# A change to a kernel

A Trainium2 kernel in raw Bass. Each change is traced through the code before it is run; then its result is given, and at the end why.

## The kernel

This version passes the check below. Parts that the changes do not touch are left out, as marked.

~~~python
from contextlib import ExitStack
import concourse.bass as bass
from concourse import mybir
P = 128
S_LEN, D = 2048, 256
HEADS, DH = 16, 16
CH = 64
KD = D // P
TILES = S_LEN // P
GROUPS = TILES // 2
NE, TOPK, FI = 16, 4, 176
FH = FI // 2
SH_I = 2 * FI
# ... lines 14 to 21 stand in the diff
STEPS = (S_LEN * TOPK + NE * (P - 1)) // P
ONE_V = 2 * DH
VC = ONE_V + 1
WIDE = 3
# ... lines 26 to 29 left out
W_GU, W_DN = KD * 2 * FI, 2 * D
TB_PAD, TB_COL = 10, 25
# ... lines 32 to 38 stand in the diff
I32 = mybir.dt.int32
ALU = mybir.AluOpType
ACT = mybir.ActivationFunctionType
AX = mybir.AxisListType
def plain(eng):
    eng.nop(nofuse=True)
def for_tiles(eng, body):
    for t in range(4):
        body(t, t, t // 2, 0)
    with eng.Fori(1, TILES // 4 - 1) as i:
        for t in range(4):
            body(4 * i + t, t, 2 * i + t // 2, i)
    last = TILES // 4 - 1
    for t in range(4):
        body(4 * last + t, t, 2 * last + t // 2, last)
# ... lines 54 to 61 left out
def runs(n, low, high=None):
    return not isinstance(n, int) or (n >= low and (high is None or n <= high))
class Chain:
    def __init__(self, eng, sem, base):
        self.eng, self.sem, self.base, self.k = eng, sem, base, 0
# ... lines 67 to 70 left out
    def wait(self, is_plain=False):
# ... lines 72 to 74 left out
def three(eng, out, pairs):
    for i, (l_hi, l_lo, r_hi, r_lo) in enumerate(pairs):
        for j, (a, b) in enumerate(((l_hi, r_hi), (l_lo, r_hi), (l_hi, r_lo))):
            mm = eng.matmul(out, a, b, start=(i + j == 0), stop=(i == len(pairs) - 1 and j == 2))
    return mm
def inverse_std(eng, ch, mv, nw, rs, nm):
# ... lines 81 to 83 left out
    for i in range(3):
        ch.mark(eng.scalar_tensor_tensor(out=a, in0=y, scalar=-0.5, in1=y, op0=ALU.mult, op1=ALU.mult)).wait()
        ch.mark(eng.tensor_tensor(b, a, v, ALU.mult)).wait()
# ... lines 87 to 104 stand in the diff
                               T["h2"][:, t, :], None).then_inc(T["disp"][t], 16)
def project_qkv(nc, A, T, ctx, own):
    def sb(name, shape, dt=F32):
        return ctx.enter_context(nc.sbuf_tensor(name, shape, dt))
    def pb(name, shape):
        return ctx.enter_context(nc.psum_tensor(name, shape, F32))
    def sem(name):
# ... lines 112 to 118 stand in the diff
    def lent(*shape):
        at, size = lent_used[0], shape[0] * shape[1] * (shape[2] if len(shape) > 2 else 1)
        lent_used[0] = at + size
        flat = T["lent"][:, at:at + size]
        return flat.rearrange("p (a b) -> p a b", a=shape[0]) if len(shape) == 2 else \
            flat.rearrange("p (a b c) -> p a b c", a=shape[0], b=shape[1])
# ... lines 125 to 131 left out
    w_raw = lent(KD, 4 * D)
    w_hl = sb("w_hl", [P, KD, 2, 3 * D], F32R)
# ... lines 134 to 140 stand in the diff
    ln_nw = sb("ln_nw", [P, 4, 2])
    ln_rs = sb("ln_rs", [P, 2])
# ... lines 143 to 146 left out
    hT = sb("hT", [P, 2, KD, 2, 2, WIN], F32R)
    q_ev = sb("q_ev", [P, 2, 2, 2 * P], F32R)
    k_ev = sb("k_ev", [P, 2, 2, 2 * WIN], F32R)
    TH = [pb(f"TH{i}", [P, 512]) for i in range(2)]
    QB = [pb(f"QB{i}", [P, 512]) for i in range(4)]
    VB = [pb(f"VB{i}", [P, 512]) for i in range(2)]
    c_ld, wm_ld, w_ld, k_ld, e_ld = sem("c_ld"), sems("wm_ld", 2), sem("w_ld"), sem("k_ld"), sem("e_ld")
# ... lines 154 to 160 stand in the diff
    qk_mm, qk_hi, qk_lo, qk_st, qk0_ld = [sem(x) for x in ("qk_mm", "qk_hi", "qk_lo", "qk_st", "qk0_ld")]
    v_mm, v_ev = sem("v_mm"), sem("v_ev")
    block = ctx.enter_context(nc.Block())
    x_t = A["x"].rearrange("(c n q) d -> n c q d", c=2, n=TILES)
    def for_groups(eng, body):
        body(0, 0, 0)
        with eng.Fori(0, GROUPS // 2 - 2) as i:
# ... lines 168 to 172 left out
    def _(eng):
        eng.dma_start(c_in[:, :], A["c"]).then_inc(c_ld, 16)
        def load_in(tiles, par):
            for j, n in enumerate(tiles):
                for c in range(2):
                    src = x_t[n, c] if not isinstance(n, int) or n >= 0 else (A["x"][0:CH, :], x_t[TILES - 1, 0])[c]
                    eng.dma_start(x_in[c * CH:(c + 1) * CH, par, j, :], src).then_inc(xin_ld[par], 16)
        load_in((-1, -1), 1)
        eng.dma_start(wmod[:, :, 0:2 * D], A["wmod"][:, :, 0:2 * D]).then_inc(wm_ld[0], 16)
        load_in((0, 1), 0)
        eng.dma_start(ident[:, :], A["ident"]).then_inc(k_ld, 16)
# ... lines 184 to 196 stand in the diff
                plain(eng)
# ... lines 198 to 214 stand in the diff
        for j, w in enumerate(("wq", "wk", "wv", "wo")):
            eng.dma_start(w_raw[:, :, j * D:(j + 1) * D], A[w]).then_inc(w_ld, 16)
        eng.dma_start(wmod[:, :, 2 * D:6 * D], A["wmod"][:, :, 2 * D:6 * D]).then_inc(wm_ld[1], 16)
        eng.dma_start(r_raw[:, :, 0:NE], A["rg"]).then_inc(e_ld, 16)
        eng.dma_start(r_raw[:, :, NE:2 * NE], A["ru"]).then_inc(e_ld, 16)
        eng.dma_start(esc[:, 0, :], A["escale"].partition_broadcast(P)).then_inc(e_ld, 16)
        eng.dma_start(esc[:, 1, :], A["ebias"].partition_broadcast(P)).then_inc(e_ld, 16)
        eng.wait_ge(c_ld, 16)
        eng.activation(c_tmp[:, 0, :], c_in[:, :], ACT.Exp, scale=-1.0).then_inc(c_exp, 1)
        def normalise_x(g, par):
# ... lines 225 to 227 left out
            for j in range(2):
                eng.activation(xn[:, j, :], x_in[:, par, j, :], ACT.Identity, bias=ln_nm[:, j:j + 1],
                               scale=ln_rs[:, j:j + 1]).then_inc(ln1_act, 1)
# ... lines 231 to 246 left out
        def group(g, u, i):
# ... lines 248 to 256 left out
            for j in range(2):
                eng.wait_ge(v_mm, 2 * g + j + 1)
                plain(eng)
                eng.activation(VW[:, bass.ds(HEADS * (2 * g + j), HEADS), 0:2 * DH].rearrange("p h (w d) -> p w h d", w=2),
                               VB[j][:, :].rearrange("p (w h d) -> p w h d", w=2, h=HEADS), ACT.Copy).then_inc(v_ev, 1)
            if isinstance(g, int) and g == GROUPS - 3:
                eng.wait_ge(wo_dve, KD)
                eng.activation(wo_hl[:, :, 0, :], w_raw[:, :, 3 * D:4 * D], ACT.Copy).then_inc(wo_hi, 1)
# ... lines 265 to 280 stand in the diff
        def modulate(g):
            eng.wait_ge(ln1_act, 2 * g + 4)
            if runs(g, 0):
                eng.wait_ge(h1_ready, g + 1)
            eng.tensor_tensor(h_t[:, :, :], xn[:, :, :], mod[:, 1:2, :].broadcast_to([P, 2, D]), ALU.mult).then_inc(ln1_mod, 1)
# ... lines 286 to 288 left out
            eng.tensor_tensor(h[:, :, :], h_t[:, :, :], mod[:, 0:1, :].broadcast_to([P, 2, D]), ALU.add).then_inc(h1_ready, 1)
# ... lines 290 to 310 left out
    def _(eng):
# ... lines 312 to 353 left out
        eng.tensor_scalar(mod[:, 2, :], VB[0][:, D:2 * D], 1.0, None, ALU.mult).then_inc(mod_cp, 1)
        eng.tensor_scalar(mod[:, 3, :], VB[1][:, 0:D], 1.0, None, ALU.add).then_inc(mod_cp, 1)
# ... lines 356 to 363 left out
                                     in1=g_tmp[:, 0, :], op0=ALU.add, op1=ALU.mult).then_inc(gate_dve, 2)
        def constants_and_out_weights():
# ... lines 366 to 372 stand in the diff
            for i in range(2):
                eng.tensor_copy(MM[i][0:MASKS, :].rearrange("p (h x) -> p h x", h=HEADS),
                                mk_raw[0:MASKS, 1:2, :].broadcast_to([MASKS, HEADS, P])).then_inc(cst, 1)
            eng.memset(VW[:, 0:TILES * HEADS, ONE_V:VC], 1.0).then_inc(cst, 1)
            eng.memset(VW[:, TILES * HEADS:, :], 0.0).then_inc(cst, 1)
# ... lines 378 to 397 left out
    def _(eng):
        def modulation(b, bank):
            for k in range(KD):
                mm = eng.matmul(bank[:, :], c_col[:, k, :], wmod[:, k, 2 * D * b:2 * D * (b + 1)], start=(k == 0),
                                stop=(k == KD - 1))
            mm.then_inc(mod_mm, 1)
        def transpose_h(g, par, tiles):
# ... lines 405 to 407 left out
            for j in tiles:
                for k in range(KD):
                    o = (2 * j + k) * P
                    mm = eng.transpose(TH[par][:, o:o + P], h[:, j, k * P:(k + 1) * P], ident[:, :])
            mm.then_inc(th1_mm, 1)
        eng.wait_ge(c_col_done, 2)
        eng.wait_ge(wm_ld[0], 16)
        modulation(0, QB[0])
# ... lines 416 to 422 stand in the diff
        eng.wait_ge(mod_cp, 2)
        def group(g, u, i):
            eng.wait_ge(hT_lo, 2 * g + 3)
            eng.wait_ge(carry, g + 1)
            for j in range(4):
                if runs(g, 1):
# ... lines 429 to 436 stand in the diff
                three(eng, dst, [(w_hl[:, k, 0, cols], w_hl[:, k, 1, cols], *src[k]) for k in range(KD)]).then_inc(qk_mm, 1)
            if runs(g, 0, GROUPS - 2):
                transpose_h(g + 1, 1 - u, (0, 1))
            for j in range(2):
# ... lines 441 to 446 left out
                for c in range(2):
                    mm = three(eng, VB[j][:, c * D:(c + 1) * D],
                               [(hT[:, u, k, 0, c, win], hT[:, u, k, 1, c, win], w_hl[:, k, 0, 2 * D:3 * D], w_hl[:, k, 1, 2 * D:3 * D])
                                for k in range(KD)])
                mm.then_inc(v_mm, 1)
        for_groups(eng, group)
def attention_and_routing(nc, A, T, ctx, own):
    def sb(name, shape, dt=F32):
        return ctx.enter_context(nc.sbuf_tensor(name, shape, dt))
    def pb(name, shape):
        return ctx.enter_context(nc.psum_tensor(name, shape, F32))
    def sem(name):
# ... lines 459 to 466 stand in the diff
    ln_mv = sb("ln2_mv", [P, 1, 2])
    ln_nw = sb("ln2_nw", [P, 4, 1])
    ln_rs = sb("ln2_rs", [P, 1])
    ln_nm = sb("ln2_nm", [P, 1])
    neg_m = sb("neg_m", [P, 2, HEADS])
    mT = sb("mT", [HEADS, 2, P], F32R)
# ... lines 473 to 485 left out
    ohw = sb("ohw", [P, 2, TOPK, NE])
    ohs = sb("ohs", [P, 2, TOPK, NE])
# ... lines 488 to 490 left out
    h2, slot_u, disp = T["h2"], T["slot_u"], T["disp"]
    X, Y = pb("X", [P, 512]), pb("Y", [P, 512])
# ... lines 493 to 499 stand in the diff
    to_mm, oT_hi, oT_lo, out_mm = sem("to_mm"), sem("oT_hi"), sem("oT_lo"), sem("out_mm")
    ln2_dve, ln2_act, ln2_mod, h2_ready = [sem(x) for x in ("ln2_dve", "ln2_act", "ln2_mod", "h2_ready")]
    th2_mm, h2T_hi, h2T_lo = sem("th2_mm"), sem("h2T_hi"), sem("h2T_lo")
    x1_st, h2_st = sems("x1_st", 4), sems("h2_st", 4)
    r_mm, r_act, r_dve, rank_mm, p_dve = [sem(x) for x in ("r_mm", "r_act", "r_dve", "rank_mm", "p_dve")]
    cnt_mm, cnt_cp = sem("cnt_mm"), sem("cnt_cp")
# ... lines 506 to 509 left out
    def _(eng):
# ... lines 511 to 519 left out
        def put_max(n, p2):
            eng.wait_ge(mt_cp, n + 1)
            plain(eng)
            if runs(n, 2):
                eng.wait_ge(st_mm, 4 * n - 4)
            eng.dma_start(MM[p2][MASKS:MASKS + 1, :].bitcast(F32).rearrange("o (h x) -> o h x", h=HEADS),
                          mT[:, p2, :].bitcast(F32)).then_inc(mm_ld[p2], 16)
        def keep_x1(n, t):
            eng.wait_ge(ln2_dve, L2_OPS * n + 1)
            plain(eng)
            eng.dma_start(T["x1_scr"][n], x1[:, t, :]).then_inc(x1_st[t], 16)
        def keep_h2(n, t):
# ... lines 532 to 544 stand in the diff
            if runs(n, 2):
                keep_h2(n - 2, (t - 2) % 4)
            if runs(n, 1):
                keep_x1(n - 1, (t - 1) % 4)
            if isinstance(n, int) and n < 4:
                for x in range(FIRST // 4 * n, FIRST // 4 * (n + 1)):
                    eng.dma_start(T["gu_first"][:, x], A["egu"][:, x]).then_inc(T["w_first"], 16)
                    eng.dma_start(T["dn_first"][:, x], A["ed"][:, x]).then_inc(T["w_first"], 16)
# ... lines 553 to 562 left out
    def _(eng):
# ... lines 564 to 571 left out
        def normalise_x1(m, tm):
# ... lines 573 to 575 left out
            eng.activation(xn2[:, :], x1[:, tm, :], ACT.Identity, bias=ln_nm[:, 0:1],
                           scale=ln_rs[:, 0:1]).then_inc(ln2_act, 1)
        def h2_hi(m, tm):
            eng.wait_ge(th2_mm, m + 1)
            eng.activation(h2T[:, tm, 0, :, :], X[:, 0:D].rearrange("p (k x) -> p k x", k=KD), ACT.Copy).then_inc(h2T_hi, 1)
        def router_exp(g, part):
            if part == 0:
# ... lines 583 to 585 left out
                    eng.wait_ge(r_dve, R_OPS * g)
                eng.activation(rt[:, 0, :, :], v[:, :, 0, :], ACT.Exp, scale=-1.0).then_inc(r_act, 1)
# ... lines 588 to 593 stand in the diff
                eng.wait_ge(st_mm, 4 * n + q + 1)
                if runs(n, 1):
                    eng.wait_ge(pv_mm, 4 * n + q - 3)
# ... lines 597 to 602 stand in the diff
                    max_out(n + 1, e + t % 2, (t + 1) % 2)
                if q == 2 and t % 2 == 0 and runs(n, 4):
                    router_exp(e - 2, 1)
            if runs(n, 2):
                h2_hi(n - 2, (t - 2) % 4)
            if runs(n, 1):
                normalise_x1(n - 1, (t - 1) % 4)
# ... lines 610 to 616 left out
        router_exp(GROUPS - 1, 0)
        router_exp(GROUPS - 1, 1)
    @block.gpsimd
    def _(eng):
        for t in range(4):
# ... lines 622 to 627 stand in the diff
                eng.wait_ge(h2_ready, m)
            eng.tensor_tensor(h2t[:, :], xn2[:, :], mod[:, 3, :], ALU.mult).then_inc(ln2_mod, 1)
            eng.wait_ge(ln2_mod, m + 1)
            if runs(m, 4):
                eng.wait_ge(th2_mm, m - 2)
                eng.wait_ge(h2_st[tm], 16 * im + 16)
                eng.wait_ge(disp[tm], 16 * TOPK * im + 16)
            eng.tensor_tensor(h2[:, tm, :], h2t[:, :], mod[:, 2, :], ALU.add).then_inc(h2_ready, 1)
        def dispatch(g, t, par):
            eng.wait_ge(p_dve, P_OPS * g + 4)
# ... lines 638 to 643 stand in the diff
                modulate(n - 1, (t - 1) % 4, i if t else i - 1)
            if t % 2 == 1 and runs(n, 5):
                dispatch(e - 2, (t - 4) % 4, (t // 2) % 2)
        for_tiles(eng, tile)
        modulate(LAST, 3, TILES // 4 - 1)
        for j in range(2):
            dispatch(GROUPS - 2, (2 * (GROUPS - 2) + j) % 4, GROUPS % 2)
    @block.vector
    def _(eng):
# ... lines 653 to 756 left out
        def tile(n, t, e, i):
            m, tm, im, p2 = n - 1, (t - 1) % 4, i if t else i - 1, (t + 1) % 2
            if runs(n, 1):
                normalise(m)
            if runs(n, 0, TILES - 2):
                row_max(n + 1, p2, 0)
            if runs(n, 1):
                o_lo(m)
            if t % 2 == 0 and runs(n, 4):
                route_scores(e - 2)
            if runs(n, 0, TILES - 2):
                row_max(n + 1, p2, 1)
                row_max(n + 1, p2, 2)
            if t % 2 == 1 and runs(n, 5):
                place(e - 2, n - 5, (t // 2) % 2, [(t - 1, 64 * (i - 1)), (t, 64 * (i - 1))] if runs(n, 9) else None)
            if runs(n, 1):
                residual(m, tm, im)
            if runs(n, 0, TILES - 2):
                row_max(n + 1, p2, 3)
            if runs(n, 2):
                h2_lo(n - 2, (t - 2) % 4)
            if runs(n, 1):
                stats(m, tm)
            if t % 2 == 0 and runs(n, 4):
                route(e - 2, (t // 2) % 2)
# ... lines 782 to 792 left out
        route_scores(GROUPS - 1)
        route(GROUPS - 1, 1)
        place(GROUPS - 1, TILES - 2, 1, [(2, 64 * im), (3, 64 * im)])
        eng.wait_ge(cnt_mm, 1)
        eng.tensor_copy(T["count"][:, :], X[:, 0:NE]).then_inc(cnt_cp, 1)
    @block.tensor
# ... lines 799 to 823 stand in the diff
            eng.wait_ge(exp_done, 4 * n + q + 1)
            for hh in range(4):
                head = 4 * q + hh
                at = (head % 8) * VC
                mm = eng.matmul(O[:, head // 8, at:at + WIDE * VC], prob[:, q, hh * P:(hh + 1) * P],
                                VW[:, bass.ds(HEADS * n + head, WIDE), :].rearrange("p h x -> p (h x)"), start=True, stop=True)
            mm.then_inc(pv_mm, 1)
        def transpose_max(n, p2):
            eng.wait_ge(s_red, 4 * n + 4)
            eng.transpose(Y[0:HEADS, 0:P], neg_m[:, p2, :], ident[:, :]).then_inc(mt_mm, 1)
        def transpose_o(m):
            eng.wait_ge(nrm, 3 * m + 3)
            for k in range(KD):
                mm = eng.transpose(Y[:, k * P:(k + 1) * P], o_n[:, k * P:(k + 1) * P], ident[:, :])
# ... lines 838 to 842 left out
        def transpose_h2(m, tm):
            eng.wait_ge(h2_ready, m + 1)
            for k in range(KD):
                mm = eng.transpose(X[:, k * P:(k + 1) * P], h2[:, tm, k * P:(k + 1) * P], ident[:, :])
            mm.then_inc(th2_mm, 1)
        def router(g, t0):
            eng.wait_ge(h2T_lo, 2 * g + 2)
            for a in range(2):
                mm = three(eng, X[:, a * 2 * NE:(a + 1) * 2 * NE],
                           [(h2T[:, t0 + a, 0, k, :], h2T[:, t0 + a, 1, k, :], r_hl[:, k, 0, :], r_hl[:, k, 1, :])
                            for k in range(KD)])
            mm.then_inc(r_mm, 1)
        def ranks(g, par):
            eng.wait_ge(r_dve, R_OPS * g + R_OPS)
            for a in range(2):
# ... lines 858 to 875 stand in the diff
                transpose_o(m)
# ... lines 877 to 891 stand in the diff
                    eng.wait_ge(ln2_dve, L2_OPS * m + 1)
                transpose_max(n1, (t + 1) % 2)
            if runs(n, 2):
                if t % 2 == 0 and runs(n, 4):
                    eng.wait_ge(r_dve, R_OPS * (e - 2) + 5)
# ... lines 897 to 911 stand in the diff
        project_out(LAST)
        eng.wait_ge(r_dve, R_OPS * (GROUPS - 2) + 5)
        transpose_h2(LAST - 1, 2)
        eng.wait_ge(h2T_lo, LAST)
        ranks(GROUPS - 2, 0)
        eng.wait_ge(p_dve, P_OPS * (GROUPS - 2) + 1)
        transpose_h2(LAST, 3)
        router(GROUPS - 1, 2)
        eng.wait_ge(r_dve, R_OPS * (GROUPS - 1) + 5)
        ranks(GROUPS - 1, 1)
        eng.wait_ge(p_dve, P_OPS * (GROUPS - 1) + 1)
        eng.matmul(X[:, 0:NE], tri[:, 1, :], msum[:, 0, 0, :], start=True, stop=True).then_inc(cnt_mm, 1)
def experts_and_output(nc, A, T, out, ctx, own):
    def sb(name, shape, dt=F32):
        return ctx.enter_context(nc.sbuf_tensor(name, shape, dt))
    def pb(name, shape):
        return ctx.enter_context(nc.psum_tensor(name, shape, F32))
    def sem(name):
        return own.enter_context(nc.semaphore(name))
    def sems(name, n):
        return [sem(f"{name}{i}") for i in range(n)]
    ident, iota_e, pack, count, gb = T["ident"], T["iota_e"], T["pack"], T["count"], T["gb"]
    xs, ys = T["xs_scr"], T["ys_scr"]
# ... lines 935 to 954 left out
    g_idx = sb("g_idx", [P, TILES, TOPK], U32)
# ... lines 956 to 962 left out
    z_in = sb("z_in", [P, 2, D])
# ... lines 964 to 970 stand in the diff
    YP = [pb(f"YP{i}", [P, 512]) for i in range(2)]
    cst_ld, sh_ld, w_rest = sem("cst_ld"), sem("sh_ld"), sem("w_rest")
    tb, col_mm, step_tab, g_tab = sem("tb"), sem("col_mm"), sem("step_tab"), sem("g_tab")
    pad_st, pad_rest, sh_split = sem("pad_st"), sem("pad_rest"), sem("sh_split")
    first_hi, first_lo, w_split = sem("first_hi"), sem("first_lo"), sem("w_split")
    xs_ld = sems("xs_ld", 4)
    xt_mm, xT_hi2, xT_lo2 = sem("xt_mm"), sem("xT_hi2"), sem("xT_lo2")
    gu_mm, silu, gated = sem("gu_mm"), sem("silu"), sem("gated")
    ht_mm, aT_hi, aT_lo = sem("ht_mm"), sem("aT_hi"), sem("aT_lo")
# ... lines 980 to 986 stand in the diff
        with eng.Fori(0, count // 4) as i:
            for e in range(4):
                row = eng.value_load(pad_i[0:1, 0, bass.ds(stride * (4 * i + e) + start, 1)], min_val=0, max_val=NE * CAP)
                eng.dma_start(xs[bass.ds(row, P), :], T["zeros"][:, :]).then_inc(signal, 16)
    @block.sync
    def _(eng):
        eng.dma_start(steps_c[:, :], A["steps"]).then_inc(cst_ld, 16)
# ... lines 994 to 999 left out
        for t in (2, 3):
            eng.wait_ge(T["disp"][t], 16 * TOPK * (TILES // 4) + 16)
        def load_x(w, t):
            if runs(w, 4):
                eng.wait_ge(xt_mm, w - 3)
            row = eng.value_load(step_i[0:1, 0, bass.ds(w, 1)], min_val=0, max_val=NE * CAP)
            eng.dma_start(x_st[:, t, :], xs[bass.ds(row, P), :]).then_inc(xs_ld[t], 16)
        def store_y(w, t):
            eng.wait_ge(y_out, w + 1)
            plain(eng)
            eng.dma_start(ys[bass.ds(P * w, P), :], y_st[:, t, :]).then_inc(ys_st[t], 16)
# ... lines 1011 to 1024 stand in the diff
            eng.dma_start(x_st[:, t, :], T["h2_scr"][n]).then_inc(xs_ld[t], 16)
        for_steps(eng, step, NS)
        store_y(NS - 2, 2)
        store_y(NS - 1, 3)
        def load_x1(n, t):
# ... lines 1030 to 1032 left out
            eng.dma_start(x1_in[:, t % 2, :], T["x1_scr"][n]).then_inc(x1_ld[t % 2], 16)
# ... lines 1034 to 1039 left out
        def tile(n, t, e, i):
            if runs(n, 0, TILES - 5):
                load_h2(n + 4, t)
            load_x1(n, t)
            if runs(n, 2):
                store_out(n - 2, (t - 2) % 4)
# ... lines 1046 to 1065 left out
        def a_hi(w, p2, k, counts=1):
# ... lines 1067 to 1093 left out
        def tile(n, t, e, i):
            w, p2 = NS + n, t % 2
            eng.wait_ge(gu_mm, w + 1)
            eng.wait_ge(gated, w - 1)
            eng.activation(g_act[:, p2, :], GU[0][:, 0:SH_I], ACT.Silu).then_inc(silu, 1)
            if runs(n, 0, TILES - 3):
                x_hi(w + 2, p2)
            eng.wait_ge(y_mm, w - 2)
            a_hi(w - 1, 1 - p2, 4 if runs(n, 1) else 2)
# ... lines 1103 to 1106 left out
    def _(eng):
# ... lines 1108 to 1120 left out
        eng.nop(nofuse=True).then_inc(w_split, 1)
# ... lines 1122 to 1144 left out
        c2.mark(eng.tensor_tensor(sdn_hl[:, :, 1, :], sdn_raw[:, :, :], sdn_hl[:, :, 0, :].bitcast(F32), ALU.subtract))
        assert c2.k == SH_OPS
# ... lines 1147 to 1163 stand in the diff
        def row(i):
            return tab[:, i, :]
        n_t, cum, before, shift, pads = row(0), row(1), row(2), row(3), row(4)
        eng.wait_ge(cst_ld, 16)
        j128, ringw, part = steps_c[:, 1:1 + NE], steps_c[:, 1 + NE:1 + 2 * NE], steps_c[:, 0:1]
        e_row, e_cap = iota_e[:, 0, :], iota_e[:, 1, :]
        def over(ap, outer):
            return (ap.unsqueeze(2) if outer else ap.unsqueeze(1)).broadcast_to([P, NE, NE])
        c.mark(eng.tensor_tensor(tab2[:, 0], over(count[:, :], True), over(j128, False), ALU.is_gt)).wait()
# ... lines 1173 to 1182 left out
        c.mark(eng.scalar_tensor_tensor(out=shift, in0=before, scalar=-float(P), in1=e_cap, op0=ALU.mult, op1=ALU.add))
# ... lines 1184 to 1190 left out
        c.mark(eng.scalar_tensor_tensor(out=col[:, 5:6], in0=part, scalar=float(P), in1=col[:, 4:5], op0=ALU.mult, op1=ALU.add))
# ... lines 1192 to 1264 left out
        def tile(n, t, e, i):
            w, p2 = NS + n, t % 2
            eng.wait_ge(silu, w + 1)
            eng.wait_ge(ht_mm, w - 1)
            eng.tensor_tensor(h_act[:, p2, :], GU[1][:, 0:SH_I], g_act[:, p2, :], ALU.mult).then_inc(gated, 1)
            if runs(n, 0, TILES - 3):
                x_lo(w + 2, p2)
            if isinstance(n, int) and n < 2:
                y_gate(w - 2, (t - 2) % 4, NS // 4 - 1)
            if runs(n, 3):
                finish_tile(n - 3, (t - 3) % 4, (4 * i + t - 3) // 2 if isinstance(i, int) else 2 * i + (t - 3) // 2,
                            i if t == 3 else i - 1)
            a_lo(w - 1, 1 - p2, 4 if runs(n, 1) else 2)
# ... lines 1278 to 1282 left out
    def _(eng):
        eng.wait_ge(tb, TB_COL)
        for a in range(2):
            mm = eng.matmul(YP[0][0:1, a * P:(a + 1) * P], pair[:, a:a + 1], ident[:, :], start=True, stop=True)
        mm.then_inc(col_mm, 1)
        eng.wait_ge(step_tab, 1)
        def transpose_x(w, t, count):
# ... lines 1290 to 1292 left out
            for k in range(KD):
                mm = eng.transpose(XT[t % 2][:, k * P:(k + 1) * P], x_st[:, t, k * P:(k + 1) * P], ident[:, :])
# ... lines 1295 to 1306 left out
        def transpose_a(w, t, tiles):
# ... lines 1308 to 1311 left out
            for k in range(tiles):
                mm = eng.transpose(HT[p2][0:FH, k * P:(k + 1) * P], h_act[:, p2, k * FH:(k + 1) * FH], ident[:, :])
# ... lines 1314 to 1355 left out
        def tile(n, t, e, i):
            w, p2 = NS + n, t % 2
            eng.wait_ge(xT_lo2, w + 1)
            eng.wait_ge(gated, w)
            for u in range(2):
                mm = three(eng, GU[u][:, 0:SH_I], [x_pairs(p2, k) + (sgu_hl[:, k, 0, u, :], sgu_hl[:, k, 1, u, :]) for k in range(KD)])
            mm.then_inc(gu_mm, 1)
            if runs(n, 0, TILES - 3):
                transpose_x(w + 2, (t + 2) % 4, NS // 4 + (i + 1) + (1 if t >= 2 else 0))
            if runs(n, 2):
                shared_down(n - 2, (t - 2) % 4)
            else:
                down(w - 2, (t - 2) % 4, load_entry(w - 2))
            transpose_a(w - 1, (t - 1) % 4, 4 if runs(n, 1) else 2)
        for_tiles(eng, tile)
        transpose_a(NS + TILES - 1, 3, 4)
        shared_down(TILES - 2, 2)
        shared_down(TILES - 1, 3)
# ... lines 1374 to 1381 stand in the diff
                            ("count", [P, NE]), ("zeros", [P, D]), ("h2", [P, 4, D])):
            T[name] = keep.enter_context(nc.sbuf_tensor(name, shape, F32))
        T["slot_u"] = keep.enter_context(nc.sbuf_tensor("slot_u", [P, 2, 2, TOPK], U32))
        T["disp"] = [keep.enter_context(nc.semaphore(f"disp{t}")) for t in range(4)]
        lent = keep.enter_context(nc.sbuf_tensor("lent", [P, FIRST * (W_GU + W_DN)], F32))
        T["w_first"] = keep.enter_context(nc.semaphore("w_first"))
        T["lent"] = lent
        T["gu_first"] = lent[:, 0:FIRST * W_GU].rearrange("p (e k x) -> p e k x", e=FIRST, k=KD)
        T["dn_first"] = lent[0:FH, FIRST * W_GU:FIRST * (W_GU + W_DN)].rearrange("p (e k x) -> p e k x", e=FIRST, k=2)
        with ExitStack() as shared:
# ... lines 1392 to 1400 stand in the diff
                project_qkv(nc, A, T, ctx, keep)
            with ExitStack() as ctx:
                attention_and_routing(nc, A, T, ctx, keep)
        with ExitStack() as ctx:
            experts_and_output(nc, A, T, out, ctx, keep)
def constants():
    import numpy as np
    q, r = np.arange(CH), np.arange(CH - 1)
    masks = np.zeros((MASKS + 1, 2, P), np.float32)
    masks[r, 0, r] = 1
    masks[CH - 1 + r, 0, CH + 1 + r] = 1
    masks[MASKS, 0, :] = 1
    hidden = np.concatenate([q[None, :] > r[:, None], q[None, :] <= r[:, None]], 0)
    masks[:MASKS, 1, :] = np.where(np.concatenate([hidden, hidden], 1), -BIG, 0.0)
# ... lines 1415 to 1436 stand in the diff
         "sgu": np.ascontiguousarray(np.stack([g["Sg"], g["Su"]]).reshape(2, SH_I, KD, P).transpose(3, 2, 0, 1)),
         "sd": cols(g["Sd"], FH)}
    return a | constants()
def kernel(**inputs):
    import numpy as np
# ... lines 1442 to 1445 left out
    A = {name[3:]: nc.dram_tensor(name, a.shape, mybir.dt.from_np(a.dtype), kind="ExternalInput").ap()
# ... lines 1447 to 1451 left out
~~~

## The check

Each version is built for the chip and then run in the instruction-level simulator with its race detector on. The run must end, and the outputs must be finite and agree with the reference within bounds. A version can fail by a data race, a semaphore race, a deadlock, NaN or inf, wrong values, a read of memory that it has not written, or a refusal by the build. The simulator fills memory that was never written with NaN and refuses most reads of bytes that still belong to an earlier tile. The race detector takes semaphore waits and drains, with what follows from them, as order. Queue order serves between TensorE's matmuls and transposes, except in the row-tile case below; on another engine it does not order a compute instruction's write after an earlier compute instruction's read, whatever the distance. It also counts as data races, when nothing orders them, two engines on one PSUM bank and 32-partition quadrant, reads included; two matmuls from different row tiles of one tiling mode into one bank and quadrant; and two Pool instructions in which different Q7 cores both read or both write the same 16 partitions, the cores being counted from each operand's start partition. A wait on an engine's compute instruction covers its earlier compute instructions. Most reads of SBUF or PSUM bytes last written under another tensor's name are refused, padding included.

## Change 1, to the kernel above

~~~diff
--- before.py
+++ after.py
@@ -14,8 +14,8 @@
 EPS = 1e-5
 SCALE = 1.0 / DH ** 0.5
 BIG = 2.0 ** 100
-ROWS = 3 * DH
-VALID = 2 * ROWS
+HALF = 2 * DH
+VALID = 3 * HALF
 MASKS = 2 * (CH - 1)
 WIN = 3 * CH
 CAP = S_LEN + P
@@ -32,7 +32,7 @@
 SH_OPS, FIN = 5, 1 + TOPK
 L1_OPS, L2_OPS = 16, 15
 R_OPS, P_OPS = 24, 5
-LD = 13 * 16
+LD = 3 * 16
 F32 = mybir.dt.float32
 F32R = mybir.dt.float32r
 U32 = mybir.dt.uint32
@@ -87,18 +87,15 @@
         to = rs[:, :] if i == 2 else y
         ch.mark(eng.scalar_tensor_tensor(out=to, in0=b, scalar=1.5, in1=y, op0=ALU.add, op1=ALU.mult)).wait()
     ch.mark(eng.scalar_tensor_tensor(out=nm[:, :], in0=mv[:, :, 0], scalar=-1.0, in1=rs[:, :], op0=ALU.mult, op1=ALU.mult))
-def load_stacked(eng, T, g, par, loaded, halves=(0, 1)):
-    Q2, K2 = T["Q2"][par], T["K2"][par]
-    for c in halves:
-        for r in range(3):
-            p0 = c * ROWS + r * DH
-            q_rows = T["q_scr"][g, r % 2].rearrange("m j (h d) (c x) -> c d (m j h) x", d=DH, c=2)
-            k_rows = T["k_scr"][g, r // 2].rearrange("m (h d) (c x) -> c d (m h) x", d=DH, c=2)
-            eng.dma_start(Q2[p0:p0 + DH].rearrange("p m j h x -> p (m j h) x")[:, :, c * CH:(c + 1) * CH].bitcast(F32),
-                          q_rows[c]).then_inc(loaded, 16)
-            eng.dma_start(K2[p0:p0 + DH, :, :].bitcast(F32), k_rows[c]).then_inc(loaded, 16)
-    if 1 in halves:
-        eng.dma_start(K2[VALID:VALID + 1, :, :].bitcast(F32), T["kv_scr"][g]).then_inc(loaded, 16)
+def load_queries(eng, T, g, loaded):
+    for r in range(3):
+        rows = T["q_scr"][g, r % 2].rearrange("m c (d h) x -> (c d) m (h x)", d=DH)
+        eng.dma_start(T["QC"][r * HALF:(r + 1) * HALF].rearrange("p (m h) j x -> p m (h j x)", m=2).bitcast(F32), rows).then_inc(loaded, 16)
+def load_keys(eng, T, g, par, m, loaded):
+    hs = slice(m * HEADS // 2, (m + 1) * HEADS // 2)
+    for r in range(3):
+        rows = T["k_scr"][g, r // 2, m].rearrange("c (d h) x -> (c d) (h x)", d=DH)
+        eng.dma_start(T["K2"][par][r * HALF:(r + 1) * HALF, hs, :].rearrange("p h x -> p (h x)").bitcast(F32), rows).then_inc(loaded, 16)
 def send_rows(eng, T, t, par):
     for k in range(TOPK):
         eng.indirect_dma_start(T["xs_scr"], bass.IndirectOffsetOnAxis(ap=T["slot_u"][:, par, t % 2, k:k + 1], axis=0),
@@ -112,7 +109,7 @@
         return own.enter_context(nc.semaphore(name))
     def sems(name, n):
         return [sem(f"{name}{i}") for i in range(n)]
-    ident, iota_e, mod, VW, Q2, K2, MM = [T[x] for x in ("ident", "iota_e", "mod", "VW", "Q2", "K2", "MM")]
+    ident, iota_e, mod, VW, K2, MM = [T[x] for x in ("ident", "iota_e", "mod", "VW", "K2", "MM")]
     mask_key, mask_qry, tri, r_hl, esc, wo_hl = [T[x] for x in ("mask_key", "mask_qry", "tri", "r_hl", "esc", "wo_hl")]
     q_scr, k_scr = T["q_scr"], T["k_scr"]
     lent_used = [0]
@@ -134,7 +131,6 @@
     r_raw = sb("r_raw", [P, KD, 2 * NE])
     mk_raw = sb("mk_raw", [MASKS + 1, 2, P])
     tri_raw = sb("tri_raw", [P, 2, P])
-    kval = sb("kval", [HEADS, 2, WIN], F32R)
     x_in = lent(2, 2, D)
     ln_st = sb("ln_st", [P, 2, 6])
     ln_mv = sb("ln_mv", [P, 2, 2])
@@ -154,7 +150,7 @@
     c_exp, c_dve, c_col_done = sem("c_exp"), sem("c_dve"), sem("c_col_done")
     mod_mm, mod_cp, gate_dve = sem("mod_mm"), sem("mod_cp"), sem("gate_dve")
     w_hi, w_lo, wo_dve, wo_hi, wo_lo, cst = [sem(x) for x in ("w_hi", "w_lo", "wo_dve", "wo_hi", "wo_lo", "cst")]
-    pre_pool, kv_st, z_set, z_st = sem("pre_pool"), sem("kv_st"), sem("z_set"), sem("z_st")
+    valid_set, z_set, z_st = sem("valid_set"), sem("z_set"), sem("z_st")
     xin_ld = sems("xin_ld", 2)
     ln1_dve, ln1_act, ln1_mod, h1_ready = [sem(x) for x in ("ln1_dve", "ln1_act", "ln1_mod", "h1_ready")]
     th1_mm, hT_hi, hT_lo, carry = sem("th1_mm"), sem("hT_hi"), sem("hT_lo"), sem("carry")
@@ -184,13 +180,11 @@
         eng.dma_start(tri_raw[:, :, :], A["tris"]).then_inc(k_ld, 16)
         eng.dma_start(mk_raw[:, :, :], A["masks"]).then_inc(k_ld, 16)
         eng.dma_start(iota_e[:, :, :], A["iotas"]).then_inc(k_ld, 16)
+        eng.dma_start(T["half"][:, :], A["halves"]).then_inc(k_ld, 16)
         eng.wait_ge(ln1_act, 2)
         load_in((2, 3), 1)
         eng.wait_ge(ln1_act, 4)
         load_in((4, 5), 0)
-        eng.wait_ge(pre_pool, 2)
-        for g in range(GROUPS):
-            eng.dma_start(T["kv_scr"][g], kval[:, 0 if g == 0 else 1, :].bitcast(F32)).then_inc(kv_st, 16)
         def group(g, u, i):
             if runs(g, 0, GROUPS - 4):
                 eng.wait_ge(ln1_act, 2 * g + 6)
@@ -198,17 +192,19 @@
                 load_in((2 * g + 6, 2 * g + 7), 1 - u)
             eng.wait_ge(qk_lo, 4 * g + 4)
             plain(eng)
-            eng.dma_start(q_scr[g].rearrange("l m j p x -> p (l m j) x"),
-                          q_ev[:, :, :, :].rearrange("p l m (j x) -> p (l m j) x", j=2).bitcast(F32)).then_inc(qk_st, 16)
-            eng.dma_start(k_scr[g].rearrange("l m p x -> p l m x"), k_ev[:, :, :, :].bitcast(F32)).then_inc(qk_st, 16)
+            eng.dma_start(q_scr[g].rearrange("l m c p x -> p (l m c) x"),
+                          q_ev[:, :, :, :].rearrange("p l m (c x) -> p (l m c) x", c=2).bitcast(F32)).then_inc(qk_st, 16)
+            eng.dma_start(k_scr[g].rearrange("l m c p x -> p (l m c) x"),
+                          k_ev[:, :, :, :].rearrange("p l m (c x) -> p (l m c) x", c=2).bitcast(F32)).then_inc(qk_st, 16)
             if isinstance(g, int) and g in (GROUPS - 3, GROUPS - 2):
-                eng.wait_ge(pre_pool, 6)
-                eng.wait_ge(kv_st, 16 * GROUPS)
                 eng.wait_ge(qk_st, 32 * g)
-                load_stacked(eng, T, 0, 0, qk0_ld, halves=(g - (GROUPS - 3),))
+                if g == GROUPS - 3:
+                    load_queries(eng, T, 0, qk0_ld)
+                for m in range(2):
+                    load_keys(eng, T, g - (GROUPS - 3), g - (GROUPS - 3), m, qk0_ld)
         for_groups(eng, group)
         eng.wait_ge(qk_st, 32 * GROUPS)
-        eng.wait_ge(qk0_ld, LD)
+        eng.wait_ge(qk0_ld, 5 * LD)
         eng.wait_ge(z_st, 16)
     @block.scalar
     def _(eng):
@@ -265,16 +261,11 @@
         for_groups(eng, group)
     @block.gpsimd
     def _(eng):
-        eng.memset(kval[:, :, :].bitcast(F32), 0.0).then_inc(pre_pool, 1)
-        eng.wait_ge(pre_pool, 1)
-        eng.memset(kval[:, 0, 0:CH].bitcast(F32), -BIG).then_inc(pre_pool, 1)
-        eng.wait_ge(pre_pool, 2)
         for i in range(2):
-            eng.memset(Q2[i][:, :, :, :, :].bitcast(F32), 0.0).then_inc(pre_pool, 1)
-        eng.wait_ge(pre_pool, 4)
-        for i in range(2):
-            eng.memset(Q2[i][VALID:VALID + 1, :, :, :, 0:CH].bitcast(F32), 1.0).then_inc(pre_pool, 1)
-        eng.wait_ge(pre_pool, 6)
+            eng.memset(K2[i][VALID:VALID + 1, :, :].bitcast(F32), 0.0).then_inc(valid_set, 1)
+        eng.wait_ge(valid_set, 2)
+        eng.memset(K2[0][VALID:VALID + 1, :, 0:CH].bitcast(F32), -BIG).then_inc(valid_set, 1)
+        eng.wait_ge(valid_set, 3)
         eng.memset(T["zeros"][:, :], 0.0).then_inc(z_set, 1)
         eng.wait_ge(z_set, 1)
         eng.dma_start(T["xs_scr"][NE * CAP:NE * CAP + P, :], T["zeros"][:, :]).then_inc(z_st, 16)
@@ -366,7 +357,7 @@
             eng.wait_ge(gate_dve, 5)
             for k in range(KD):
                 eng.tensor_tensor(w_raw[:, k, 3 * D:4 * D], w_raw[:, k, 3 * D:4 * D], gate_a[:, :], ALU.mult).then_inc(wo_dve, 1)
-            eng.wait_ge(k_ld, 64)
+            eng.wait_ge(k_ld, 80)
             eng.tensor_copy(mask_key[:, :], mk_raw[:, 0, :]).then_inc(cst, 1)
             eng.tensor_copy(mask_qry[:, :], mk_raw[0:MASKS, 1, :]).then_inc(cst, 1)
             eng.tensor_copy(tri[:, :, :], tri_raw[:, :, :]).then_inc(cst, 1)
@@ -416,7 +407,7 @@
         eng.wait_ge(wm_ld[1], 16)
         modulation(1, VB[0])
         modulation(2, VB[1])
-        eng.wait_ge(k_ld, 64)
+        eng.wait_ge(k_ld, 80)
         transpose_h(-1, 1, (1,))
         transpose_h(0, 0, (0, 1))
         eng.wait_ge(w_lo, 1)
@@ -429,8 +420,8 @@
                     eng.wait_ge(qk_lo, 4 * g + j - 3)
                 cols = slice((j // 2) * D + (j % 2) * P, (j // 2) * D + (j % 2) * P + P)
                 if j < 2:
-                    dst = QB[j][:, 0:2 * P].rearrange("p (t c x) -> p t c x", t=2, c=2)
-                    src = [[hT[:, u, k, hl, :, CH:WIN].rearrange("p c (t x) -> p t c x", t=2) for hl in range(2)] for k in range(KD)]
+                    dst = QB[j][:, 0:2 * P].rearrange("p (c x) -> p c x", c=2)
+                    src = [[hT[:, u, k, hl, :, CH:WIN] for hl in range(2)] for k in range(KD)]
                 else:
                     dst = QB[j][:, 0:2 * WIN]
                     src = [[hT[:, u, k, hl, :, :] for hl in range(2)] for k in range(KD)]
@@ -459,8 +450,10 @@
         return own.enter_context(nc.semaphore(name))
     def sems(name, n):
         return [sem(f"{name}{i}") for i in range(n)]
-    ident, iota_e, pack, mod, VW, Q2, K2, MM = [T[x] for x in ("ident", "iota_e", "pack", "mod", "VW", "Q2", "K2", "MM")]
+    ident, iota_e, pack, mod, VW, QC, K2, MM = [T[x] for x in ("ident", "iota_e", "pack", "mod", "VW", "QC", "K2", "MM")]
     mask_key, mask_qry, tri, r_hl, esc, wo_hl = [T[x] for x in ("mask_key", "mask_qry", "tri", "r_hl", "esc", "wo_hl")]
+    half = T["half"]
+    Q2 = [sb(f"Q2_{i}", [VALID + 1, HEADS, 2, CH], F32R) for i in range(4)]
     x_res = sb("x_res", [P, 4, D])
     x1 = sb("x1", [P, 4, D])
     ln_st = sb("ln2_st", [P, 6])
@@ -493,7 +486,8 @@
     SB = [pb(f"SB{i}", [P, 512]) for i in range(2)]
     TB = [pb(f"TB{i}", [P, 512]) for i in range(2)]
     O = pb("O", [P, 2, 512])
-    first, xres_ld, qk_ld = sem("first"), sems("xres_ld", 4), sem("qk_ld")
+    first, xres_ld = sem("first"), sems("xres_ld", 4)
+    q_ld, keys_ld, q_spread, ones_set, kv_zero = sem("q_ld"), sems("keys_ld", 2), sem("q_spread"), sem("ones_set"), sem("kv_zero")
     s_mm, s_red, mt_mm, mt_cp = sem("s_mm"), sem("s_red"), sem("mt_mm"), sem("mt_cp")
     mm_ld = sems("mm_ld", 2)
     st_mm, exp_done, pv_mm, nrm = sem("st_mm"), sem("exp_done"), sem("pv_mm"), sem("nrm")
@@ -532,13 +526,23 @@
             eng.wait_ge(h2_ready, n + 1)
             plain(eng)
             eng.dma_start(T["h2_scr"][n], h2[:, t, :]).then_inc(h2_st[t], 16)
+        def queries_in(g):
+            eng.wait_ge(q_spread, 4 * g)
+            if not isinstance(g, int):
+                plain(eng)
+            load_queries(eng, T, g, q_ld)
+        def keys_in(g, par, m):
+            eng.wait_ge(st_mm, 8 * g - 10 if m == 0 else 8 * g - 8)
+            plain(eng)
+            load_keys(eng, T, g, par, m, keys_ld[m])
+        queries_in(1)
         put_max(0, 0)
         def tile(n, t, e, i):
-            if t % 2 == 0 and runs(n, 0, TILES - 3):
-                if runs(n, 2):
-                    eng.wait_ge(st_mm, 4 * n)
-                    plain(eng)
-                load_stacked(eng, T, e + 1, (t // 2 + 1) % 2, qk_ld)
+            if t % 2 == 1 and runs(n, 0, TILES - 4):
+                queries_in(e + 2)
+                keys_in(e + 2, (t // 2) % 2, 0)
+            if t % 2 == 0 and runs(n, 2, TILES - 3):
+                keys_in(e + 1, (t // 2 + 1) % 2, 1)
             load_res(n, t)
             if runs(n, 0, TILES - 2):
                 put_max(n + 1, (t + 1) % 2)
@@ -588,6 +592,15 @@
             else:
                 eng.wait_ge(r_dve, R_OPS * g + 7)
                 eng.activation(rt[:, 6, :, :], rt[:, 5, :, :], ACT.Exp).then_inc(r_act, 1)
+        def spread(n, t, c, count):
+            if count is not None:
+                eng.wait_ge(q_ld, LD * count)
+            if runs(n, 4):
+                eng.wait_ge(st_mm, 4 * n - 12)
+            eng.activation(Q2[t][0:VALID, :, c, :], QC[:, :, t % 2, :], ACT.Copy, scale=half[0:VALID, c:c + 1]).then_inc(q_spread, 1)
+        for n in range(2):
+            for c in range(2):
+                spread(n, n, c, None)
         max_out(0, 0, 0)
         def tile(n, t, e, i):
             for q in range(4):
@@ -597,6 +610,8 @@
                 eng.activation(prob[:, q, :], TB[q % 2][:, :], ACT.Exp, scale=SCALE).then_inc(exp_done, 1)
                 if q == 0 and runs(n, 1):
                     o_hi(n - 1)
+                if q < 2 and runs(n, 0, TILES - 3):
+                    spread(n + 2, (t + 2) % 4, q, e + 1)
                 if q == 0 and t % 2 == 0 and runs(n, 4):
                     router_exp(e - 2, 0)
                 if q == 2 and runs(n, 0, TILES - 2):
@@ -622,6 +637,10 @@
             r = P // 4 * t
             eng.dma_start(T["xs_scr"][NE * CAP + r:NE * CAP + r + P // 4, :],
                           T["zeros"][r:r + P // 4, :]).then_inc(disp[t], 16)
+        for x in range(4):
+            eng.memset(Q2[x][VALID:VALID + 1, :, 1, :].bitcast(F32), 0.0).then_inc(ones_set, 1)
+            eng.memset(Q2[x][VALID:VALID + 1, :, 0, :].bitcast(F32), 1.0).then_inc(ones_set, 1)
+        eng.wait_ge(ones_set, 8)
         def modulate(m, tm, im):
             eng.wait_ge(ln2_act, m + 1)
             if runs(m, 1):
@@ -638,6 +657,11 @@
             plain(eng)
             send_rows(eng, T, t, par)
         def tile(n, t, e, i):
+            if isinstance(n, int) and n == 2:
+                eng.wait_ge(h2_ready, 1)
+                eng.wait_ge(st_mm, 8)
+                eng.memset(K2[0][VALID:VALID + 1, :, 0:CH].bitcast(F32), 0.0).then_inc(kv_zero, 1)
+                eng.wait_ge(kv_zero, 1)
             if t % 2 == 1 and runs(n, 5):
                 dispatch(e - 2, (t - 5) % 4, (t // 2) % 2)
             if runs(n, 1):
@@ -799,25 +823,27 @@
     def _(eng):
         def keys(par, head, j):
             return K2[par][:, head, CH * j:CH * (j + 2)]
-        def queries(par, head, j):
-            return Q2[par][:, head // 8, j, head % 8, :]
-        def scores(n, j, par, q):
+        def queries(t, head):
+            return Q2[t][:, head].rearrange("p c x -> p (c x)")
+        def scores(n, t, q):
+            j, par = t % 2, t // 2
             if runs(n, 1) or q >= 2:
                 eng.wait_ge(s_red, 4 * n + q - 1)
             bank = SB[q % 2]
             eng.matmul(bank[:, :].rearrange("p (h x) -> p h x", h=4), mask_qry[:, :],
                        mask_key[0:MASKS, :].unsqueeze(1).broadcast_to([MASKS, 4, P]), start=True, stop=True)
             for hh in range(4):
-                mm = eng.matmul(bank[:, hh * P:(hh + 1) * P], queries(par, 4 * q + hh, j), keys(par, 4 * q + hh, j),
+                mm = eng.matmul(bank[:, hh * P:(hh + 1) * P], queries(t, 4 * q + hh), keys(par, 4 * q + hh, j),
                                 start=False, stop=True, skip_group_check=True)
             mm.then_inc(s_mm, 1)
-        def scores_t(n, j, par, p2, q):
+        def scores_t(n, t, q):
+            j, par, p2 = t % 2, t // 2, t % 2
             if runs(n, 1) or q >= 2:
                 eng.wait_ge(exp_done, 4 * n + q - 1)
             bank = TB[q % 2]
             eng.matmul(bank[:, :], mask_key[:, :], MM[p2][:, 4 * P * q:4 * P * (q + 1)], start=True, stop=True)
             for hh in range(4):
-                mm = eng.matmul(bank[:, hh * P:(hh + 1) * P], keys(par, 4 * q + hh, j), queries(par, 4 * q + hh, j),
+                mm = eng.matmul(bank[:, hh * P:(hh + 1) * P], keys(par, 4 * q + hh, j), queries(t, 4 * q + hh),
                                 start=False, stop=True, skip_group_check=True)
             mm.then_inc(st_mm, 1)
         def weigh(n, q):
@@ -858,18 +884,21 @@
                 eng.matmul(X[:, a * NE:(a + 1) * NE], tri[:, 0, :], mask_e[:, par, a, :], start=True, stop=False)
                 mm = eng.matmul(X[:, a * NE:(a + 1) * NE], tri[:, 1, :], msum[:, par, a, :], start=False, stop=True)
             mm.then_inc(rank_mm, 1)
+        eng.wait_ge(ones_set, 8)
+        eng.wait_ge(q_spread, 2)
         for q in range(4):
-            scores(0, 0, 0, q)
+            scores(0, 0, q)
         transpose_max(0, 0)
-        scores(1, 1, 0, 0)
+        eng.wait_ge(q_spread, 4)
+        scores(1, 1, 0)
         def tile(n, t, e, i):
-            j, par, p2, m = t % 2, (t // 2) % 2, t % 2, n - 1
-            n1, j1, par1 = n + 1, (t + 1) % 2, ((t + 1) // 2) % 2
+            par, p2, m = (t // 2) % 2, t % 2, n - 1
+            n1, t1 = n + 1, (t + 1) % 4
             more = runs(n, 0, TILES - 2)
             eng.wait_ge(mm_ld[p2], 16 * e + 16)
-            scores_t(n, j, par, p2, 0)
+            scores_t(n, t, 0)
             if more:
-                scores(n1, j1, par1, 1)
+                scores(n1, t1, 1)
             if runs(n, 1):
                 if more:
                     eng.wait_ge(mt_cp, n + 1)
@@ -877,15 +906,17 @@
             if t % 2 == 1 and runs(n, 5):
                 eng.wait_ge(h2T_lo, n - 2)
                 ranks(e - 2, par)
-            scores_t(n, j, par, p2, 1)
+            scores_t(n, t, 1)
             if more:
-                scores(n1, j1, par1, 2)
+                if t % 2 == 1 and runs(n, 3):
+                    eng.wait_ge(keys_ld[1], LD * e)
+                scores(n1, t1, 2)
             weigh(n, 0)
             if runs(n, 1):
                 project_out(m)
-            scores_t(n, j, par, p2, 2)
+            scores_t(n, t, 2)
             if more:
-                scores(n1, j1, par1, 3)
+                scores(n1, t1, 3)
             weigh(n, 1)
             if more:
                 if runs(n, 1):
@@ -897,15 +928,18 @@
                 if t % 2 == 1 and runs(n, 5):
                     eng.wait_ge(p_dve, P_OPS * (e - 2) + 1)
                 transpose_h2(n - 2, (t - 2) % 4)
-            scores_t(n, j, par, p2, 3)
+            scores_t(n, t, 3)
             weigh(n, 2)
             weigh(n, 3)
             if t % 2 == 1 and runs(n, 3):
                 router(e - 1, (t - 3) % 4)
             if runs(n, 0, TILES - 3):
-                if t % 2 == 0:
-                    eng.wait_ge(qk_ld, LD * (e + 1))
-                scores(n + 2, t % 2, ((t + 2) // 2) % 2, 0)
+                eng.wait_ge(q_spread, 2 * n + 6)
+                if t % 2 == 0 and runs(n, 2):
+                    eng.wait_ge(keys_ld[0], LD * e)
+                if isinstance(n, int) and n == 2:
+                    eng.wait_ge(kv_zero, 1)
+                scores(n + 2, (t + 2) % 4, 0)
         for_tiles(eng, tile)
         eng.wait_ge(ln2_dve, L2_OPS * (LAST - 1) + 1)
         transpose_o(LAST)
@@ -964,7 +998,6 @@
     y_in = sb("y_in", [P, 4, TOPK, D])
     o_st = sb("o_st", [P, 2, D])
     w_now = sb("w_now", [P, 2, TOPK])
-    idx_now = sb("idx_now", [P, 4, TOPK], U32)
     XT = [pb(f"XT{i}", [P, 512]) for i in range(2)]
     GU = [pb(f"GU{i}", [P, 512]) for i in range(2)]
     HT = [pb(f"HT{i}", [P, 512]) for i in range(2)]
@@ -980,7 +1013,7 @@
     y_mm, y_out = sem("y_mm"), sem("y_out")
     ys_st = sems("ys_st", 4)
     x1_ld, y_gt, fin_dve, o_out = sems("x1_ld", 2), sems("y_gt", 4), sem("fin_dve"), sems("o_out", 2)
-    w_cp, idx_cp = sem("w_cp"), sem("idx_cp")
+    w_cp = sem("w_cp")
     block = ctx.enter_context(nc.Block())
     ITEMS = NS + TILES
     def write_pads(eng, start, stride, count, signal):
@@ -1011,14 +1044,14 @@
         for t in range(4):
             load_x(t, t)
         def step(w, t, i, first, last):
-            if runs(w, 2):
-                store_y(w - 2, (t - 2) % 4)
             if isinstance(w, int) and w == 3:
                 eng.wait_ge(pad_rest, 16 * NE // 2)
             if runs(w, 0, NS - 5):
                 load_x(w + 4, t)
             else:
                 load_h2(w + 4 - NS, t)
+            if runs(w, 2):
+                store_y(w - 2, (t - 2) % 4)
         def load_h2(n, t):
             eng.wait_ge(xt_mm, NS + n - 3)
             plain(eng)
@@ -1147,17 +1180,12 @@
         eng.wait_ge(g_tab, 1)
         for t in range(4):
             eng.wait_ge(ys_st[t], 16 * (NS // 4) + 16)
-        def tile(n, t, e, i):
-            if runs(n, 4):
+        for n in range(TILES):
+            if n >= 4:
                 eng.wait_ge(fin_dve, FIN * (n - 3))
-            plain(eng)
-            eng.tensor_copy(idx_now[:, t, :], g_idx[:, bass.ds(n, 1), :].rearrange("p o k -> p (o k)")).then_inc(idx_cp, 1)
-            eng.wait_ge(idx_cp, n + 1)
-            plain(eng)
             for k in range(TOPK):
-                eng.indirect_dma_start(y_in[:, t, k, :], None, ys,
-                                       bass.IndirectOffsetOnAxis(ap=idx_now[:, t, k:k + 1], axis=0)).then_inc(y_gt[t], 16)
-        for_tiles(eng, tile)
+                eng.indirect_dma_start(y_in[:, n % 4, k, :], None, ys,
+                                       bass.IndirectOffsetOnAxis(ap=g_idx[:, n, k:k + 1], axis=0)).then_inc(y_gt[n % 4], 16)
     @block.vector
     def _(eng):
         c = Chain(eng, tb, 0)
@@ -1374,8 +1402,8 @@
 def program(nc, A, out):
     with ExitStack() as keep:
         T = {}
-        for name, shape in (("q_scr", (GROUPS, 2, 2, 2, P, P)), ("k_scr", (GROUPS, 2, 2, P, 2 * WIN)),
-                            ("kv_scr", (GROUPS, HEADS, WIN)), ("x1_scr", (TILES, P, D)), ("h2_scr", (TILES, P, D)),
+        for name, shape in (("q_scr", (GROUPS, 2, 2, 2, P, P)), ("k_scr", (GROUPS, 2, 2, 2, P, WIN)),
+                            ("x1_scr", (TILES, P, D)), ("h2_scr", (TILES, P, D)),
                             ("xs_scr", (NE * CAP + P, D)), ("ys_scr", (STEPS_RUN * P, D))):
             T[name] = nc.dram_tensor(name, shape, F32).ap()
         for name, shape in (("ident", [P, P]), ("iota_e", [P, 2, NE]), ("gb", [P, D]), ("pack", [P, TILES, 3 * TOPK]),
@@ -1392,9 +1420,10 @@
             for name, shape, dt in (("mod", [P, 4, D], F32), ("VW", [P, TILES * HEADS + WIDE - 1, VC], F32), ("esc", [P, 2, NE], F32),
                                     ("mask_key", [MASKS + 1, P], F32R), ("mask_qry", [MASKS, P], F32R),
                                     ("tri", [P, 2, P], F32R), ("r_hl", [P, KD, 2, 2 * NE], F32R),
-                                    ("wo_hl", [P, KD, 2, D], F32R)):
+                                    ("wo_hl", [P, KD, 2, D], F32R), ("half", [P, 2], F32),
+                                    ("QC", [VALID, HEADS, 2, CH], F32R)):
                 T[name] = shared.enter_context(nc.sbuf_tensor(name, shape, dt))
-            for name, shape in (("Q2", [VALID + 1, 2, 2, HEADS // 2, P]), ("K2", [VALID + 1, HEADS, WIN]),
+            for name, shape in (("K2", [VALID + 1, HEADS, WIN]),
                                 ("MM", [MASKS + 1, HEADS * P])):
                 T[name] = [shared.enter_context(nc.sbuf_tensor(f"{name}_{i}", shape, F32R)) for i in range(2)]
             with ExitStack() as ctx:
@@ -1415,22 +1444,25 @@
     tris = np.zeros((P, 2, P), np.float32)
     tris[:, 0, :] = np.triu(np.ones((P, P)), 1)
     tris[:, 1, :] = 1
+    halves = (np.arange(P)[:, None] // DH % 2 == np.arange(2)[None, :]).astype(np.float32)
     e = np.arange(NE, dtype=np.float32)
     iotas = np.broadcast_to(np.stack([e, e * CAP]), (P, 2, NE))
     ring = np.where(np.arange(NE) % RING == RING - 1, 1 - RING, 1)
     steps = np.concatenate([np.arange(P)[:, None], np.tile(P * e, (P, 1)), np.tile(ring, (P, 1))], 1)
-    return {"steps": steps.astype(np.float32), "ident": np.eye(P, dtype=np.float32), "masks": masks, "tris": tris,
+    return {"steps": steps.astype(np.float32), "ident": np.eye(P, dtype=np.float32), "masks": masks, "tris": tris, "halves": halves,
             "iotas": np.ascontiguousarray(iotas, dtype=np.float32)}
 def host_layout(x):
     import numpy as np
     def cols(w, kp):
         w = np.asarray(w)
         return np.ascontiguousarray(w.T.reshape(-1, kp, w.shape[0]).transpose(1, 0, 2))
+    def by_dim(w):
+        return np.asarray(w).reshape(2, HEADS // 2, DH, D).transpose(0, 2, 1, 3).reshape(D, D)
     g = {k.replace("L0_ffn_", "").replace("L0_attn_", "").replace("L0_", ""): np.asarray(v) for k, v in x.items()}
     w = g["w_qkv"]
     a = {"x": g["x"][0], "c": np.ascontiguousarray(g["c"].reshape(KD, P).T),
          "wmod": np.ascontiguousarray(g["wmod"].reshape(KD, P, 6 * D).transpose(1, 0, 2)),
-         "wq": cols(w[0:D], P), "wk": cols(w[D:2 * D], P), "wv": cols(w[2 * D:], P), "wo": cols(g["w_out"], P),
+         "wq": cols(by_dim(w[0:D]), P), "wk": cols(by_dim(w[D:2 * D]), P), "wv": cols(w[2 * D:], P), "wo": cols(g["w_out"], P),
          "rg": cols(g["rg_w"], P), "ru": cols(g["ru_w"], P), "escale": g["extra_scale"], "ebias": g["extra_bias"],
          "egu": np.ascontiguousarray(np.concatenate([g["Wg"], g["Wu"]], 1).reshape(NE, 2 * FI, KD, P).transpose(3, 0, 2, 1)),
          "ed": np.ascontiguousarray(g["Wd"].reshape(NE, D, 2, FH).transpose(3, 0, 2, 1)),
~~~

### Trace

1. The diff, in order.
- Constants: `HALF = 32`, `VALID = 96` (as before), `LD = 48`.
- `load_stacked` becomes `load_queries` (into `QC`) and `load_keys` (into `K2`).
- Projection block: `kval`, `kv_scr` and `pre_pool` go. `half`, `valid_set`, a fifth `k_ld` DMA, new `q_scr`/`k_scr` layouts, and a Pool fill of `K2` row 96.
- Attention block: four `Q2` tensors, filled by `spread` on ScalarE. `q_ld`, `keys_ld`, `q_spread`, `ones_set` and `kv_zero` are new.
- TensorE: calls indexed by `t`, with new waits.
- Experts: `load_x` moves ahead of `store_y`, and the gather reads `g_idx` directly.
- Host: `halves`, and `by_dim` on wq and wk.

2. Layout. `by_dim` reshapes to (2, 8, 16, D) and swaps to (m, d, h), so row p = 8d + h of half m. "m c (d h) x -> (c d) m (h x)" on `q_scr[g, l]` has d stride 8·128 = 1024 and c stride 16384 = 16·1024, so (c d) is one stride over 32 rows. For keys, d stride is 1536 and c stride is 24576 = 16·1536. Destination runs are 8·2·64 = 1024 and 8·192 = 1536 elements, which match. The query matmul now writes (c, x) with x = 128 = two tiles of 64, which is the (j, 64) that `QC` expects. Head is 8m + h on both sides.

3. Does the masked product equal the old one? `halves` is `p // 16 % 2 == c`, so row 32r + 16c' + d survives only for c' = c. Column (c, x) of `Q2` therefore meets only chunk c of `K2`. The pairs r%2, r//2 give hi·hi, lo·hi and hi·lo, as before. Row 96 is 1 for c = 0 and 0 for c = 1, against -BIG in columns 0:64 of group 0 only. The values agree.

4. Who writes each byte first? `QC` rows 0:96 come from three 32-row DMAs over both m. `K2` rows 0:96 come from 3 x 2 DMAs, and row 96 from Pool, zero and then -BIG behind `eng.wait_ge(valid_set, 2)`. `Q2` rows 0:96 come from `spread`, and row 96 from eight memsets that TensorE awaits with `ones_set, 8`. `half` is the fifth `k_ld` DMA; both printed waits became 80. No row is left unwritten.

5. `qk0_ld`: at g = 5, queries(0) is 3 DMAs and keys(0) is 6; at g = 6, keys(1) is 6. That makes 15·16 = 240 = `5 * LD`. The preceding `qk_st` waits of 160 and 192 are unchanged and stand for groups 0..4 and 0..5, while groups 0 and 1 are read. The guard on reuse of `q_ev` lies in left-out lines.

6. Query pipeline. ScalarE first spreads tiles 0 and 1 (`q_spread` = 4). Sync's `queries_in(1)` waits 4, so `QC` is no longer being read. At n = 0, `spread(2, 2, q, 1)` waits `q_ld` 48. Sync at n = 1 waits `q_spread` 8 (tiles 2 and 3 spread) and loads group 2; n = 2 waits 96. A middle trip, n = 6 (e = 3), waits 192, which is groups 1..4. The last, n = 13, has e = 6 and waits 336 = 7·48, groups 1..7. Each reload waits for readers that themselves waited on the full earlier count, so partial increments of two loads cannot mix.

7. Is `Q2[t]` overwritten too early? Tile 4 waits `st_mm` 4·4 − 12 = 4, all of tile 0's `scores_t`; TensorE issued tile 0's `scores` before them. TensorE reads tile n+2 after `q_spread` 2n + 6: 6 for tile 2, 32 for tile 15. Those are 2·(tile + 1), both halves written.

8. Key halves. For g = 2, m = 0 waits `st_mm` 6, which is `scores_t(1, q=1)`, the last reader of heads 0..7. m = 1 waits 8, the last reader of heads 8..15. TensorE takes `keys_ld[0]` at 48·e before `scores(n + 2, …, 0)`: n = 2 is 48, n = 12 is 288. `keys_ld[1]` is taken before `scores(n1, t1, 2)`: n = 3 is 48, n = 13 is 288. Six loads per half give exactly 288. Parity: n = 1 has par 0 for g = 2, and n = 3 has par 1 for g = 3.

9. Can sync's new blocking stop TensorE? Sync at n = 1 waits for ScalarE's spread after exp(1, 1), hence for `scores_t(1, 1)`. That needs `mm_ld[1]` from `put_max(1, 1)`, issued at sync n = 0, and s_red 8 for the interleaved `scores(2, 1)`, reached in Vector's tile 0. At n = 3 the same holds with `put_max(3)` issued at n = 2. The `keys_ld[1]` wait of TensorE n = 3 stands after `scores_t(3, 1)` and is fed from sync n = 2. Residual inputs for tile n are first used at n + 1, so the delayed `load_res` feeds nothing that sync awaits before issuing it. No cycle.

10. `kv_zero`: Pool at n = 2 waits `st_mm` 8, after every use of group 0's keys. Tiles 2 and 3 use `K2[1]`, and tile 4's first score waits `kv_zero`. The key DMAs touch only rows 0:96. The Trainium skill's GPSIMD page says consecutive Pool instructions do not synchronise the cores. A memset starting at 96 may use other cores than one starting at 0; `h2_ready, 1` before it and `kv_zero, 1` after it separate the neighbours, as `valid_set, 3` and `ones_set, 8` do elsewhere.

11. Operand legality: `spread` takes a [96, 1] fp32 scale, and the Trainium skill's ScalarE page allows per-partition scale pointers. Multiplying by 1 or 0 is exact for the hi/lo parts. Memset starts at 96 are quadrant starts.

12. Experts. At step w, `load_x(w + 4)` waits `xt_mm` w + 1, met by TensorE's transpose two items ahead, at w − 2. The slot that work may need frees from stores several sync steps earlier, so moving `store_y(w − 2)` after the load closes no ring. The gather's `g_idx` is covered by `g_tab`, and slot reuse by `FIN * (n - 3)`, as before; offsets are now static.

13. Space: projection loses about 32 KiB of `Q2` and gains 8 KiB of `QC`. Attention gains 8 KiB net: four 8 KiB `Q2` replace two of 16 KiB, plus `QC`. `FIRST` and several shapes are left out, so the total cannot be formed.

14. Nothing traced fails. The riskiest new access is the split reload of `K2` under running scores, closed by `eng.wait_ge(st_mm, 8 * g - 10 if m == 0 else 8 * g - 8)` and the two `keys_ld` waits. The residual doubt is the 8 KiB in attention and left-out lines. The forecast is a pass.

Verdict before the run: it passes the check (chance of passing: 82 in 100).

### Result

The version passed the check. It also gave the right result on a Trainium2 chip.

## Why change 1 passed

A near version failed with a data race:

~~~text
RaceCondition: Serialization hazard (Pool instruction with Q7 core 6 writing SBUF partitions 96-111 then Pool instruction with Q7 core 0 writing SBUF partitions 96-111): the earlier instruction is Pool instruction #52 and engine Pool is only synchronized with Pool instructions through #51 when the current instruction issues; two Q7 cores both reading, or both writing, the same 16 SBUF partitions at the same time can corrupt data and hang the Pool engine (seen on trn2 hardware). Make the Pool engine wait for the earlier instruction's completion before it issues the current one.
Earlier instruction:
[cut]
~~~

From that version to this one:

~~~diff
--- before.py
+++ after.py
@@ -658,4 +658,9 @@
             send_rows(eng, T, t, par)
         def tile(n, t, e, i):
+            if isinstance(n, int) and n == 2:
+                eng.wait_ge(h2_ready, 1)
+                eng.wait_ge(st_mm, 8)
+                eng.memset(K2[0][VALID:VALID + 1, :, 0:CH].bitcast(F32), 0.0).then_inc(kv_zero, 1)
+                eng.wait_ge(kv_zero, 1)
             if t % 2 == 1 and runs(n, 5):
                 dispatch(e - 2, (t - 5) % 4, (t // 2) % 2)
@@ -664,8 +669,4 @@
             if t % 2 == 1 and runs(n, 5):
                 dispatch(e - 2, (t - 4) % 4, (t // 2) % 2)
-            if isinstance(n, int) and n == 2:
-                eng.wait_ge(st_mm, 8)
-                eng.memset(K2[0][VALID:VALID + 1, :, 0:CH].bitcast(F32), 0.0).then_inc(kv_zero, 1)
-                eng.wait_ge(kv_zero, 1)
         for_tiles(eng, tile)
         modulate(LAST, 3, TILES // 4 - 1)
~~~

The easiest place to break is Pool's one-row memset of `K2[0]` at n = 2. It starts at partition 96, and the cores are counted from the operand's start, so core 0 writes partitions 96-111. The `h2` add in `modulate` starts at partition 0, so there core 6 writes them. The message gives the rule: Pool must wait for the earlier instruction before it issues the later.

The near version ran the memset after `modulate(1)`, behind only `eng.wait_ge(st_mm, 8)`. That add had no wait after it, while the multiply before it was covered by `eng.wait_ge(ln2_mod, m + 1)`. Pool #52 is therefore likely the add, and #51 the multiply; the cut message does not name them. Here the memset comes before `modulate(1)`. No dispatch runs at n = 2, so the last Pool compute is `modulate(0)`'s add, covered by `eng.wait_ge(h2_ready, 1)`. `eng.wait_ge(kv_zero, 1)` orders the memset before the next multiply. `eng.wait_ge(st_mm, 8)` still keeps it after tile 1's scores, and TensorE takes `kv_zero` before tile 4's. The fill at start ends in `valid_set, 3`, and the `Q2` fill, all from partition 96, in `ones_set, 8`.

The trace in hindsight. Step 10 decided it: it named the lines on both sides of the memset, though it said only that it "may use other cores"; it is core 0 against core 6. No number recounts wrong. Step 5 claims that 160 and 192 "stand for groups 0..4 and 0..5", but at g = 5 increments for 192 had been issued, and at g = 6 for 224. The DMA page says partial counts can mix, so that claim needs the left-out `q_ev` reuse waits. Step 12 leaned on left-out step code, and step 13 left the space total open. The result settles the fit in space and shows no race or deadlock in the simulated run; the chip run gave right values.

To carry over. When a Pool instruction starting at a nonzero partition is placed among full-height Pool instructions, check for a completion wait on the instruction before it and on its own completion before the next.
